# A change to a kernel

A Trainium2 kernel in raw Bass. Each change is traced through the code before it is run; then its result is given, and at the end why.

## The inputs

From the reference program:

~~~python
kernel_name = 'mk_audio_tower_d1_tok_audfeat2048_r4_5f5965'
~~~

The reference program's inputs, by name, type and shape:

~~~text
x: float32 [64, 250, 64]
L0_tok_W: float32 [1024, 512]
L0_tok_b: float32 [512]
L0_tok_g1: float32 [1024]
L0_tok_b1: float32 [1024]
L0_tok_g2: float32 [512]
L0_tok_b2: float32 [512]
L0_attn_Wq: float32 [512, 512]
L0_attn_Wk: float32 [512, 512]
L0_attn_Wv: float32 [512, 512]
L0_attn_Wo: float32 [512, 512]
L0_attn_gamma: float32 [32]
L0_attn_beta: float32 [32]
L0_ffn_gate_w: float32 [64, 512]
L0_ffn_w_gate: float32 [64, 512, 352]
L0_ffn_w_up: float32 [64, 512, 352]
L0_ffn_w_down: float32 [64, 352, 512]
L0_ffn_sw_gate: float32 [512, 704]
L0_ffn_sw_up: float32 [512, 704]
L0_ffn_sw_down: float32 [704, 512]
~~~

## The kernel

This version passes the check below. Parts that the changes do not touch are left out, as marked.

~~~python
from contextlib import ExitStack
import concourse.bass as bass
from concourse import mybir
ALU = mybir.AluOpType
ACT = mybir.ActivationFunctionType
AX = mybir.AxisListType
F32 = mybir.dt.float32
F16 = mybir.dt.float16
U32 = mybir.dt.uint32
P = 128
SEQ = 15
TILE = 8 * SEQ
EPS_TOK, EPS = 1e-6, 1e-5
TOP = 6
CAP = 64
BANK = 512
def build(nc, x, w_tok, b_tok, g1, b1, g2, b2, wq_t, wk_t, wv_t, wo_t, gamma, beta, gate_t,
          w_gate, w_up, w_down, sw_gate, sw_up, sw_down, out):
    TOK, IN = x.shape
    HID = w_tok.shape[1]
    TILES = TOK // TILE
    PAIRS = TILES // 2
    KI, KH = IN // P, HID // P
    D = gamma.shape[0]
    HEADS = HID // D
    E, _, I = w_gate.shape
    IC = [(c * P, min(P, I - c * P)) for c in range(-(-I // P))]
    SI = sw_gate.shape[1]
    ROW = HID + E
    ALL = TOK + CAP
    HALF = PAIRS * TILE
    EPAIRS = E // 2
    ROUND = 4
    ROUNDS = EPAIRS // ROUND
    SPAN = 32
    SH = SI // 2
    HC = [(c * P, min(P, SH - c * P)) for c in range(-(-SH // P))]
    assert ROUNDS == TILES and SH <= BANK
    table = nc.dram_tensor("table", [ALL, ROW], F32).ap()
    ctx = ExitStack()
    with ctx:
        def sb(name, shape, dt=F32):
            return ctx.enter_context(nc.sbuf_tensor(name, shape, dt))
        start = {}
        def sem(name, first=0):
            s = ctx.enter_context(nc.semaphore(name))
            start[name] = first
            return s
        def done(eng, s, n, each=1):
            eng.wait_ge(s, (n + 1) * each + start[s.name])
        def reusable(eng, s, n, depth):
            assert start[s.name] >= depth
            eng.wait_ge(s, n + 1 + start[s.name] - depth)
        def held(eng, s, value, carrier):
            eng.wait_ge(s, value)
            eng.sem_inc(carrier, 1)
        bank = [ctx.enter_context(nc.psum_tensor(f"bank{i}", [P, BANK], F32)) for i in range(8)]
        H = sb("H", [TILE, TILES, HID])
# ... lines 59 to 61 left out
        GU = 2 * KH * I
        WD = 2 * len(IC) * HID
        def ring_slot(t):
            d = t[:, 0:WD].rearrange("p (e c n) -> p e c n", e=2, c=len(IC))
            g = t[:, WD:WD + GU].rearrange("p (e c i) -> p e c i", e=2, c=KH)
            u = t[:, WD + GU:RING].rearrange("p (e c i) -> p e c i", e=2, c=KH)
            return g, u, d
        RING = 2 * GU + WD
        ring0 = sb("ring0", [P, RING])
        WORDS = KI * HID + 4 * KH * HID
        wmem = sb("wmem", [P, WORDS])
        wt = wmem[:, 0:KI * HID].rearrange("p (c n) -> p c n", c=KI)
        def attn_w(i):
            a = KI * HID + i * KH * HID
            return wmem[:, a:a + KH * HID].rearrange("p (c n) -> p c n", c=KH)
        wq, wk, wv, wo = (attn_w(i) for i in range(4))
        assert KH * SI <= KI * HID and KH * SI + 2 * len(HC) * HID <= 3 * KH * HID
        swg = wmem[:, 0:KH * SI].rearrange("p (c n) -> p c n", c=KH)
        swu = wmem[:, KI * HID:KI * HID + KH * SI].rearrange("p (c n) -> p c n", c=KH)
# ... lines 81 to 84 left out
        WORK = 21300
# ... lines 86 to 88 left out
        def carve(part, words):
            a = work_words[part]
            work_words[part] += words
            assert work_words[part] <= WORK - (2 * GU if part == 0 else RING), (part, work_words)
            return work[:, a:a + words]
        oh = carve(0, CAP * E // 2).bitcast(F16).rearrange("p (h s a) -> p h s a", h=2, s=CAP)
        slot_no = carve(0, CAP * EPAIRS // 2).bitcast(F16).rearrange("p (s a) -> p s a", s=CAP)
        listed = carve(0, 2 * BANK)
        b2r = carve(0, HID)
# ... lines 98 to 105 left out
        DENSE_EARLY = work_words[0]
# ... lines 107 to 141 left out
        FAR = 1024.0
        CHOICE_FLOOR = -87.3
        logits_now = sb("logits_now", [TILE, E])
        choice = sb("choice", [TILE, E])
        best = sb("best", [TILE, 8])
        besti = sb("besti", [TILE, 8], U32)
        bestf = sb("bestf", [TILE, 8])
        expert_no = sb("expert_no", [TILE, E])
        equal = sb("equal", [TILE, E, TOP])
        mask = sb("mask", [TILE, E], F16)
        before = sb("before", [TILE, E], F16)
        place = sb("place", [TILE, 2, EPAIRS], F16)
        upper = sb("upper", [TILE, TILE], F16)
        ones_b = sb("ones_b", [TILE, TILE], F16)
        token_no = sb("token_no", [TILE, SPAN], F16)
        own_slot = sb("own_slot", [P, SPAN])
        empty_row = sb("empty_row", [P, 1])
        out_half = sb("out_half", [P, 1])
        rowsum = sb("rowsum", [TILE, TILES])
        token = sb("token", [P, EPAIRS])
        row_f = sb("row_f", [P, EPAIRS])
        row_in = sb("row_in", [P, EPAIRS], U32)
        row_out = sb("row_out", [P, EPAIRS], U32)
        list_in = sb("list_in", [P, ROUND], U32)
        list_out = sb("list_out", [P, ROUND], U32)
        w_now = sb("w_now", [P, ROUND])
        w_tok_in = sem("w_tok_in")
        w_qkv_in = sem("w_qkv_in")
        w_o_in = sem("w_o_in")
        small_in = sem("small_in")
        rows_in = sem("rows_in")
        x_in = sem("x_in")
        carry_p = sem("carry_p")
        carry_v = sem("carry_v")
        consts = sem("consts")
        consts_v = sem("consts_v")
        x_st = sem("x_st"); x_mv = sem("x_mv"); x_sd = sem("x_sd"); x_rs = sem("x_rs")
        x_n = sem("x_n")
        x_tp = sem("x_tp")
        x_ev = sem("x_ev")
        h_mm = sem("h_mm", 1)
        h_add = sem("h_add", 1)
        h_st = sem("h_st"); h_mv = sem("h_mv"); h_sd = sem("h_sd"); h_rs = sem("h_rs")
        h_nm = sem("h_nm"); h_g = sem("h_g"); h_b = sem("h_b")
        a_st = sem("a_st"); a_mv = sem("a_mv"); a_sd = sem("a_sd"); a_rs = sem("a_rs")
        a_ok = sem("a_ok")
        a_tp = sem("a_tp", 1)
        a_ev = sem("a_ev")
        qkv_mm = sem("qkv_mm", 3)
        v_ev = sem("v_ev")
        qk_g = sem("qk_g")
        qk_b = sem("qk_b")
        qk_s = sem("qk_s"); qk_m = sem("qk_m"); qk_c = sem("qk_c")
        qk_sq = sem("qk_sq"); qk_v = sem("qk_v", 1); qk_sd = sem("qk_sd"); qk_r = sem("qk_r")
        qk_ok = sem("qk_ok")
        qk_tp = sem("qk_tp", 2)
        k_ev = sem("k_ev", 2)
        q_ev = sem("q_ev", 2)
        s_mm = sem("s_mm", 4)
        s_sq = sem("s_sq", 4)
        s_ok = sem("s_ok")
        pv_mm = sem("pv_mm", 1)
        z_add = sem("z_add"); z_inv = sem("z_inv")
        o_ok = sem("o_ok", 2)
        o_mm = sem("o_mm", 1)
        r_add = sem("r_add")
        r_st = sem("r_st"); r_mv = sem("r_mv"); r_sd = sem("r_sd"); r_rs = sem("r_rs")
        x2_ok = sem("x2_ok")
        x2_out = sem("x2_out")
        x2_tp = sem("x2_tp", 1)
        x2_ev = sem("x2_ev")
        lg_mm = sem("lg_mm", 1)
        lg_ev = sem("lg_ev", 2)
        x2T_ev = sem("x2T_ev", 2)
        sw_in = sem("sw_in")
        zero_out = sem("zero_out")
        rt = sem("rt")
        place_mm = sem("place_mm")
        idx_mm = sem("idx_mm", 1)
        list_add = sem("list_add", 3)
        rt_exp = sem("rt_exp")
        sc = sem("sc")
        score_out = sem("score_out")
        ls = sem("ls")
        h_out = sem("h_out")
        PIECES = 7
        w_in = [[sem(f"w_in{i}_{k}") for k in range(PIECES)] for i in range(2)]
        xg_in = [sem(f"xg_in{i}") for i in range(ROUND)]
        w_cp = sem("w_cp")
        xg_tp = sem("xg_tp", 2)
        xg_ev = sem("xg_ev", 1)
        g_mm = sem("g_mm", 2)
        u_mm = sem("u_mm", 2)
        silu = sem("silu", 2)
        h_ok = sem("h_ok", 1)
        h_tp = sem("h_tp", 2)
        hT_ev = sem("hT_ev", 1)
        y_mm = sem("y_mm", 2)
        y_ev = sem("y_ev", 1)
        added = sem("added")
        added_all = sem("added_all", 4)
        sx_cp = sem("sx_cp")
        sgu_mm = sem("sgu_mm")
        s_silu = sem("s_silu")
        sh_ok = sem("sh_ok")
        sh_tp = sem("sh_tp", 2)
        shT_ev = sem("shT_ev", 1)
        sy_mm = sem("sy_mm", 1)
        sy_ev = sem("sy_ev", 1)
        s_added = sem("s_added", 1)
        list_cp = sem("list_cp")
        list_out_cp = sem("list_out_cp")
        mem_zero = sem("mem_zero")
        merged = sem("merged")
        def tile_rows(a, t, c):
            return a[bass.ds(t * TILE, TILE), :].rearrange("t (c q) -> t c q", c=c)
        gamma_row = gamma.rearrange("(a d) -> a d", a=1)
        beta_row = beta.rearrange("(a d) -> a d", a=1)
        def piece(sp, i, k, pair):
            g, u, d = wring[i]
            n = I // P
            if k < 4:
                w, src, h = ((g, w_gate), (u, w_up))[k // 2] + (k % 2,)
                to, of = w[:, h], src[bass.ds(2 * pair + h, 1)].rearrange("e (p c) i -> p (e c) i", p=P)
            elif k < 6:
                h = k - 4
                to = d[:, h, 0:n, :]
                of = w_down[bass.ds(2 * pair + h, 1), 0:n * P, :].rearrange("e (c p) n -> p (e c) n", p=P)
            else:
                to = d[0:I - n * P, :, n, :]
                of = w_down[bass.ds(2 * pair, 2), n * P:I, :].rearrange("e p n -> p e n")
            sp.dma_start(to, of).then_inc(w_in[i][k], 16)
        def load_pair(sp, i, pair):
            for k in range(PIECES):
                piece(sp, i, k, pair)
        AHEAD = 3
        def load_pair_again(sp, i, pair, turn_no):
            for k in range(PIECES):
                if k in (0, 2):
                    done(sp, (g_mm, None, u_mm)[k], pair)
                if k == 4:
                    done(sp, y_mm, pair)
                j, before = (i, turn_no + 1) if k >= AHEAD else (1 - i, turn_no + i)
                sp.wait_ge(w_in[j][(k - AHEAD) % PIECES], 16 * before + 16)
                piece(sp, i, k, pair + 2)
        def heads(v):
            return v[0:TILE, :].rearrange("p (h d) -> p h d", d=D)
        def bcast_head(r):
            return r[:, :].unsqueeze(1).to_broadcast([TILE, HEADS, D])
        def per_head(s):
            return s.unsqueeze(2).to_broadcast([TILE, 2 * HEADS, D])
        RT_MASK, RT_PLACE, RT_ONE_HOT, RT_STEPS = 8, 9, 11, 12
        RT_CHOICE = 3
        LISTED = 5
        ZEROED = 16 * (2 + ALL // (2 * P))
        block = ctx.enter_context(nc.Block())
        @block.sync
        def _(sp):
            sp.dma_start(xin[0:TILE], tile_rows(x, 0, KI)).then_inc(x_in, 16)
            sp.dma_start(g1c[:, :], g1).then_inc(small_in, 16)
            sp.dma_start(b1c[:, :], b1).then_inc(small_in, 16)
            for c in (0, KI // 2):
                sp.dma_start(wt[:, c:c + KI // 2, :],
                             w_tok[c * P:(c + KI // 2) * P, :].rearrange("(c p) n -> p c n", p=P))\
                    .then_inc(w_tok_in, 16)
            sp.dma_start(b_row[0:TILE, :], b_tok.to_broadcast([TILE, HID])).then_inc(rows_in, 16)
            sp.dma_start(g2r[0:TILE, :], g2.to_broadcast([TILE, HID])).then_inc(rows_in, 16)
            sp.dma_start(b2r[0:TILE, :], b2.to_broadcast([TILE, HID])).then_inc(rows_in, 16)
            sp.dma_start(gam[:, :], gamma_row.to_broadcast([TILE, D])).then_inc(rows_in, 16)
            sp.dma_start(bet[:, :], beta_row.to_broadcast([TILE, D])).then_inc(rows_in, 16)
            done(sp, x_tp, 0)
            sp.dma_start(xin[0:TILE], tile_rows(x, 1, KI)).then_inc(x_in, 16)
            for w, s in ((wq, wq_t), (wk, wk_t), (wv, wv_t)):
                sp.dma_start(w, s.rearrange("(p c) n -> p c n", p=P)).then_inc(w_qkv_in, 16)
            sp.dma_start(wo, wo_t.rearrange("(c p) n -> p c n", p=P)).then_inc(w_o_in, 16)
            sp.dma_start(gt[:, :, :], gate_t.rearrange("(p c) n -> p c n", p=P)).then_inc(w_o_in, 16)
            load_pair(sp, 0, 0)
            def dense_turn(t, more):
                if more:
                    done(sp, x_tp, t + 1)
                    sp.dma_start(xin[0:TILE], tile_rows(x, t + 2, KI)).then_inc(x_in, 16)
                done(sp, r_add, t)
                sp.dma_start(out[bass.ds(t * TILE, TILE), :].rearrange("t (a n) -> t a n", a=1),
                             H[:, bass.ds(t, 1), :]).then_inc(h_out, 16)
                done(sp, x2_ok, t)
                sp.dma_start(table[bass.ds(t * TILE, TILE), 0:HID].rearrange("t (c q) -> t c q", c=KH),
                             x2[0:TILE]).then_inc(x2_out, 16)
            dense_turn(0, True)
            sp.wait_ge(zero_out, ZEROED)
            for k in range(4):
                piece(sp, 1, k, 1)
            with sp.Fori(1, TILES - 2) as t:
                dense_turn(t, True)
            done(sp, h_mm, TILES - 1)
            sp.dma_start(swg, sw_gate.rearrange("(p c) n -> p c n", p=P)).then_inc(sw_in, 16)
            dense_turn(TILES - 2, False)
            done(sp, qkv_mm, 3 * TILES - 1)
            sp.dma_start(swu, sw_up.rearrange("(p c) n -> p c n", p=P)).then_inc(sw_in, 16)
            for h in range(2):
                a, n, c = h * SH, SH // P, h * len(HC)
                sp.dma_start(swd[:, c:c + n, :], sw_down[a:a + n * P, :].rearrange("(c p) n -> p c n", p=P))\
                    .then_inc(sw_in, 16)
                sp.dma_start(swd[0:SH - n * P, c + n, :], sw_down[a + n * P:a + SH, :]).then_inc(sw_in, 16)
            done(sp, o_mm, TILES - 1)
            for k in range(4, PIECES):
                piece(sp, 1, k, 1)
            dense_turn(TILES - 1, False)
            sp.wait_ge(sc, 3)
            sp.dma_start(table[0:TOK, HID:ROW].rearrange("(t p) e -> p t e", p=TILE), logits[:, :, :])\
                .then_inc(score_out, 16)
            with sp.Fori(0, EPAIRS // 2 - 1) as j:
                for i in range(2):
                    load_pair_again(sp, i, 2 * j + i, j)
            sp.wait_ge(merged, 16)
        @block.gpsimd
        def _(pool):
            def pool_done(s, n):
                held(pool, s, n + 1 + start[s.name], carry_p)
            for s in (added_all, s_added):
                pool.sem_inc(s, start[s.name])
            nc.gpsimd.memset(ident[:, :], 0.0)
            nc.gpsimd.memset(seen[:, :], 1.0)
            nc.gpsimd.memset(upper[:, :], 1.0).then_inc(consts, 1)
            pool.wait_ge(consts, 1)
            nc.gpsimd.affine_select(out=ident[:, :], in_=ident[:, :], compare_op=ALU.not_equal, fill=1.0,
                                    base=0, pattern=[[-1, P]], channel_multiplier=1).then_inc(consts, 1)
            nc.gpsimd.affine_select(out=upper[:, :], in_=upper[:, :], compare_op=ALU.is_gt, fill=0.0,
                                    base=0, pattern=[[1, TILE]], channel_multiplier=-1).then_inc(consts, 1)
            v = seen[:, :].rearrange("k (b i) -> k b i", i=SEQ)
            for n, (pat, base, cm) in enumerate((([[-SEQ, TILE // SEQ], [0, SEQ]], 0, 1),
                                                 ([[SEQ, TILE // SEQ], [0, SEQ]], SEQ - 1, -1),
                                                 ([[SEQ, TILE // SEQ], [1, SEQ]], 0, -1))):
                nc.gpsimd.affine_select(out=v, in_=v, compare_op=ALU.is_ge, fill=0.0, base=base,
                                        pattern=pat, channel_multiplier=cm).then_inc(consts, 1)
                pool.wait_ge(consts, 4 + n)
            nc.gpsimd.iota(expert_no[:, :], pattern=[[1, E]], base=0, channel_multiplier=0,
                           allow_small_or_imprecise_dtypes=True)
            nc.gpsimd.iota(token_no[:, :], pattern=[[0, SPAN]], base=1, channel_multiplier=1,
                           allow_small_or_imprecise_dtypes=True)
            nc.gpsimd.iota(empty_row[:, :], pattern=[[0, 1]], base=TOK + 1, channel_multiplier=1,
                           allow_small_or_imprecise_dtypes=True)
            nc.gpsimd.iota(slot_no[0:TILE], pattern=[[1, CAP], [0, EPAIRS]], base=-int(FAR), channel_multiplier=0,
                           allow_small_or_imprecise_dtypes=True)
            nc.gpsimd.memset(before[:, :], 0.0)
            nc.gpsimd.memset(listed, 0.0)
            nc.gpsimd.memset(qB, 0.0).then_inc(consts, 1)
            pool.wait_ge(rows_in, 80)
            def add_beta(t):
                for b in range(2):
                    pool_done(qk_g, 2 * t + b)
                    half = qk[0:TILE, b * HID:(b + 1) * HID].rearrange("p (h d) -> p h d", d=D)
                    nc.gpsimd.tensor_tensor(half, half, bcast_head(bet), ALU.add).then_inc(qk_b, 1)
            def mask_scores(t):
                for g in range(KH):
                    pool_done(s_sq, t * KH + g)
                    v4 = att[0:TILE, g, :].rearrange("p (j q) -> p j q", j=4)
                    nc.gpsimd.tensor_tensor(v4, v4, seen[:, :].unsqueeze(1).to_broadcast([TILE, 4, TILE]),
                                            ALU.mult).then_inc(s_ok, 1)
            pool.wait_ge(w_o_in, 32)
            nc.gpsimd.memset(zeros, 0.0).then_inc(mem_zero, 1)
            pool.wait_ge(mem_zero, 1)
            pool.dma_start(table[TOK:ALL, :], zeros[0:CAP, 0:ROW]).then_inc(zero_out, 16)
            pool.dma_start(out[TOK:ALL, :], zeros[0:CAP, 0:HID]).then_inc(zero_out, 16)
            for a in range(ALL, 2 * ALL, 2 * P):
                pool.dma_start(out[a:a + 2 * P, :].rearrange("(p r) n -> p (r n)", p=P), zeros).then_inc(zero_out, 16)
            add_beta(0)
            with pool.Fori(0, TILES - 1) as t:
                mask_scores(t)
                add_beta(t + 1)
            mask_scores(TILES - 1)
            def gather(q, pair):
                pool_done(list_cp, pair)
                nc.gpsimd.indirect_dma_start(
                    out=xg[q], out_offset=None, in_=table,
                    in_offset=bass.IndirectOffsetOnAxis(ap=list_in[:, q:q + 1], axis=0),
                    bounds_check=ALL - 1, oob_is_err=True).then_inc(xg_in[q], 16)
            def gather_again(q, pair):
                pool_done(xg_tp, pair - ROUND)
                pool_done(w_cp, pair - ROUND)
                gather(q, pair)
            def add_shared(t, pairs):
                pool_done(sy_ev, t)
                pool.dma_start(out[bass.ds(t * TILE, TILE), :], s_y[0:TILE, :], accum_op=ALU.add).then_inc(added, 16)
                held(pool, added, 16 * (pairs + t) + 16, carry_p)
                pool.sem_inc(s_added, 1)
            def expert_turn(q, pair, r, more):
                shared = q == ROUND - 1 and (not isinstance(pair, int) or r + 1 < TILES)
                if shared:
                    add_shared(r + 1, pair)
                tiles = r + 1 + shared
                pool_done(y_ev, pair)
                pool_done(list_out_cp, pair)
                nc.gpsimd.indirect_dma_start(
                    out=out, out_offset=bass.IndirectOffsetOnAxis(ap=list_out[:, q:q + 1], axis=0),
                    in_=ys[q], in_offset=None, bounds_check=2 * ALL - 1, oob_is_err=True,
                    compute_op=ALU.add).then_inc(added, 16)
                if more:
                    gather_again((q + 1) % ROUND, pair + ROUND + 1)
                held(pool, added, 16 * (pair + tiles) + 16, carry_p)
                pool.sem_inc(added_all, 1)
            pool.wait_ge(x2_out, 16 * TILES)
            pool.wait_ge(score_out, 16)
            pool.wait_ge(zero_out, ZEROED)
            for q in range(ROUND):
                gather(q, q)
            gather_again(0, ROUND)
            pool.wait_ge(h_out, 16 * TILES)
            add_shared(0, 0)
            with pool.Fori(0, ROUNDS - 2) as r:
                for q in range(ROUND):
                    expert_turn(q, ROUND * r + q, r, True)
            for pair in range(EPAIRS - 2 * ROUND, EPAIRS):
                expert_turn(pair % ROUND, pair, pair // ROUND, pair + ROUND + 1 < EPAIRS)
            pool.dma_start(out[0:TOK, :].rearrange("(p r) n -> p (r n)", p=TOK // 8),
                           out[ALL:ALL + TOK, :].rearrange("(p r) n -> p (r n)", p=TOK // 8),
                           accum_op=ALU.add, max_dma_last_dim=4 * HID).then_inc(merged, 16)
            pool.wait_ge(merged, 16)
        @block.scalar
        def _(act_):
            for s in (k_ev, s_sq, lg_ev, x2T_ev, silu, xg_ev, y_ev, shT_ev, sy_ev):
                act_.sem_inc(s, start[s.name])
            def by_chunk(b, n=KH):
                return b[:, 0:n * TILE].rearrange("p (c q) -> p c q", c=n)
            def root(k, before, after, t, e):
                done(act_, before, t)
                nc.scalar.activation(sd[:, k:k + 1], mv[:, k, 1:2], ACT.Sqrt, bias=e[0:TILE, 0:1])\
                    .then_inc(after, 1)
            def patches_turned(t):
                done(act_, x_tp, t)
                reusable(act_, h_mm, t, 1)
                for c in range(KI):
                    ins = nc.scalar.activation(xT[:, c, :], by_chunk(bank[4 + c // 4])[:, c % 4, :], ACT.Identity,
                                               bias=b1c[:, c:c + 1], scale=g1c[:, c:c + 1])
                ins.then_inc(x_ev, 1)
            def a_turned(t):
                done(act_, a_tp, t)
                reusable(act_, qkv_mm, 3 * t + 2, 3)
                nc.scalar.copy(aT, by_chunk(bank[3])).then_inc(a_ev, 1)
            def v_taken(t):
                done(act_, qkv_mm, 3 * t + 2)
                if not isinstance(t, int) or t:
                    done(act_, pv_mm, t - 1)
                nc.scalar.copy(vv[0:TILE, :], bank[6][0:TILE, :]).then_inc(v_ev, 1)
            def qk_squared(t):
                done(act_, qk_c, t)
                reusable(act_, qk_v, t, 1)
                nc.scalar.activation(sq[0:TILE, :], qk[0:TILE, :], ACT.Square).then_inc(qk_sq, 1)
            def qk_root(t):
                done(act_, qk_v, t)
                nc.scalar.activation(hsd[:, :], hvar[:, :], ACT.Sqrt, bias=eps[0:TILE, 0:1], scale=1.0 / D)\
                    .then_inc(qk_sd, 1)
            def k_turned(t):
                done(act_, qk_tp, 2 * t)
                reusable(act_, s_mm, 4 * t + 3, 4)
                for b in range(2, 4):
                    nc.scalar.copy(qB[D * b:D * b + D, :, b, :], by_chunk(bank[0])[D * b:D * b + D])
                done(act_, qk_tp, 2 * t + 1)
                nc.scalar.copy(kT, by_chunk(bank[1])).then_inc(k_ev, 1)
            def scores_squared(t, groups):
                for g in groups:
                    done(act_, s_mm, t * KH + g)
                    nc.scalar.activation(att[0:TILE, g, :], bank[4 + g % 3][0:TILE, 0:4 * TILE],
                                         ACT.Square, scale=float(D) ** -0.5).then_inc(s_sq, 1)
            def x2_turned(t):
                done(act_, x2_tp, t)
                reusable(act_, lg_mm, t, 1)
                nc.scalar.copy(x2_now, by_chunk(bank[3])).then_inc(x2_ev, 1)
            def x2_kept(t):
                nc.scalar.copy(X2T[:, :, bass.ds(t * TILE, TILE)], by_chunk(bank[3])).then_inc(x2T_ev, 1)
            def logits_taken(t):
                done(act_, lg_mm, t)
                nc.scalar.copy(logits_now[:, :], bank[3][0:TILE, 0:E]).then_inc(lg_ev, 1)
            def dense_turn(t, first=False, last=False, more=True):
                k_turned(t)
                if not first:
                    x2_turned(t - 1)
                    x2_kept(t - 1)
                scores_squared(t, (0,))
                if not last:
                    root(1, h_mv, h_sd, t + 1, eps_tok)
                scores_squared(t, (1, 2, 3))
                if not first:
                    logits_taken(t - 1)
                if not last:
                    root(2, a_mv, a_sd, t + 1, eps)
                    a_turned(t + 1)
                if more:
                    root(0, x_mv, x_sd, t + 2, eps_tok)
                if not last:
                    v_taken(t + 1)
                if more:
                    patches_turned(t + 2)
                if not last:
                    qk_squared(t + 1)
                    qk_root(t + 1)
# ... lines 537 to 549 left out
            dense_turn(0, first=True)
            with act_.Fori(1, TILES - 2) as t:
                dense_turn(t)
            dense_turn(TILES - 2, more=False)
            dense_turn(TILES - 1, last=True, more=False)
            x2_turned(TILES - 1)
            x2_kept(TILES - 1)
# ... lines 557 to 559 left out
            def turned(q, pair):
                done(act_, xg_tp, pair)
                reusable(act_, u_mm, pair, 2)
                nc.scalar.copy(xgT[q % 2], bank[2][:, :].rearrange("p (c q) -> p c q", c=KH)).then_inc(xg_ev, 1)
            def gated(q, pair):
                done(act_, g_mm, pair)
                reusable(act_, h_tp, pair, 2)
                nc.scalar.activation(act[q % 2], bank[0][:, 0:I], ACT.Silu).then_inc(silu, 1)
            def result(q, pair):
                done(act_, y_mm, pair)
                reusable(act_, added_all, pair, ROUND)
                nc.scalar.copy(ys[q], bank[4][:, :]).then_inc(y_ev, 1)
            def s_gated(t, h):
                done(act_, sgu_mm, 2 * t + h)
                reusable(act_, sh_tp, 2 * t + h, 2)
                nc.scalar.activation(s_a[0:TILE, h, :], bank[5][0:TILE, 0:SH], ACT.Silu).then_inc(s_silu, 1)
            def s_turned(t, h):
                done(act_, sh_tp, 2 * t + h)
                reusable(act_, sy_mm, t, 1)
                full = SH // P
                c = h * len(HC)
                nc.scalar.copy(s_hT[:, c:c + full, :],
                               bank[7][:, 0:full * TILE].rearrange("p (c q) -> p c q", q=TILE))
                nc.scalar.copy(s_hT[0:SH - full * P, c + full, :],
                               bank[7][0:SH - full * P, full * TILE:(full + 1) * TILE]).then_inc(shT_ev, 1)
            def s_result(t):
                done(act_, sy_mm, t)
                reusable(act_, s_added, t, 1)
                nc.scalar.copy(s_y[0:TILE, :], bank[5][0:TILE, :]).then_inc(sy_ev, 1)
            def expert_turn(q, p, r):
                if not isinstance(p, int) or p + 1 < EPAIRS:
                    gated(q + 1, p + 1)
                if q == ROUND - 1 and (not isinstance(p, int) or r + 1 < TILES):
                    s_result(r + 1)
                if not isinstance(p, int) or p + 2 < EPAIRS:
                    turned(q + 2, p + 2)
                result(q, p)
                if isinstance(p, int) and r + 1 >= TILES:
                    return
                if q == 0:
                    s_gated(r + 1, 0)
                elif q == 1:
                    s_turned(r + 1, 0)
                    s_gated(r + 1, 1)
                elif q == 2:
                    s_turned(r + 1, 1)
            s_gated(0, 0)
# ... lines 607 to 612 left out
            s_result(0)
            with act_.Fori(0, ROUNDS - 1) as r:
                for q in range(ROUND):
                    expert_turn(q, ROUND * r + q, r)
            for q in range(ROUND):
                expert_turn(q, EPAIRS - ROUND + q, ROUNDS - 1)
        @block.vector
        def _(v):
# ... lines 621 to 626 left out
            def patch_stats(t):
                held(v, x_in, 16 * t + 16, carry_v)
                for b in range(2):
                    ins = nc.vector.bn_stats(st_x[:, b, :], xin[0:TILE, b * KI // 2:(b + 1) * KI // 2, :]
                                             .rearrange("p c q -> p (c q)"))
                ins.then_inc(x_st, 1)
                held(v, x_st, t + 1, carry_v)
                nc.vector.bn_aggr(mv[:, 0, :], st_x[:, :, :].rearrange("p a b -> p (a b)")).then_inc(x_mv, 1)
            def norm_stats(k, t, s_in, s_st, s_mv):
                held(v, s_in, t + 1 + start[s_in.name], carry_v)
                nc.vector.bn_stats(st_h[:, k - 1, :], H[:, bass.ds(t, 1), :].rearrange("p a n -> p (a n)"))\
                    .then_inc(s_st, 1)
                held(v, s_st, t + 1, carry_v)
                nc.vector.bn_aggr(mv[:, k, :], st_h[:, k - 1, :]).then_inc(s_mv, 1)
            def inverse(k, t, s_sd, s_rs):
                done(v, s_sd, t)
                nc.vector.reciprocal(rs[:, k:k + 1], sd[:, k:k + 1]).then_inc(s_rs, 1)
                done(v, s_rs, t)
            def normed(k, to, of):
                return nc.vector.tensor_scalar(to, of, mv[:, k, 0:1], rs[:, k:k + 1], ALU.subtract, ALU.mult)
            def patch_norm(t):
                inverse(0, t, x_sd, x_rs)
                normed(0, xin[0:TILE], xin[0:TILE]).then_inc(x_n, 1)
            def chunks(view):
                return view.rearrange("p a (q c) -> p (a c) q", c=KH)
            def token_row(t):
                done(v, h_mm, t)
                row = H[:, bass.ds(t, 1), :]
                nc.vector.tensor_tensor(row, bank[2][0:TILE, :].unsqueeze(1), b_row[0:TILE, :].unsqueeze(1),
                                        ALU.add).then_inc(h_add, 1)
# ... lines 657 to 669 left out
            def q_turned(t):
                done(v, qk_tp, 2 * t)
                reusable(v, s_mm, 4 * t + 3, 4)
                for b in range(2):
                    ins = nc.vector.tensor_copy(qB[D * b:D * b + D, :, b, :],
                                                bank[0][D * b:D * b + D, 0:4 * TILE].rearrange("p (g q) -> p g q", g=KH))
                ins.then_inc(q_ev, 1)
            def divided(t):
                done(v, pv_mm, t)
                reusable(v, o_ok, t, 1)
                nc.vector.tensor_scalar(zi, bank[2][:, 0:4 * TILE], EPS, None, ALU.add).then_inc(z_add, 1)
                done(v, z_add, t)
                nc.vector.reciprocal(zi, zi).then_inc(z_inv, 1)
                done(v, z_inv, t)
                reusable(v, o_mm, t, 1)
                nc.vector.tensor_tensor(oT.rearrange("p c q -> p (c q)"), bank[7][:, 0:4 * TILE], zi, ALU.mult)\
                    .then_inc(o_ok, 1)
            def by_gamma(t, b):
                done(v, qkv_mm, 3 * t + b)
                reusable(v, qk_tp, 2 * t + b, 2)
                nc.vector.tensor_tensor(
                    qk[0:TILE, b * HID:(b + 1) * HID].rearrange("p (h d) -> p h d", d=D),
                    bank[4 + b][0:TILE, :].rearrange("p (h d) -> p h d", d=D),
                    gam[:, :].unsqueeze(1).to_broadcast([TILE, HEADS, D]), ALU.mult).then_inc(qk_g, 1)
            def qk_centred(t):
                done(v, qk_b, 2 * t + 1)
                nc.vector.tensor_reduce(hsum[:, :], heads(qk), AX.X, ALU.add).then_inc(qk_s, 1)
                done(v, qk_s, t)
                nc.vector.tensor_scalar(hsum[:, :], hsum[:, :], 1.0 / D, None, ALU.mult).then_inc(qk_m, 1)
                done(v, qk_m, t)
                nc.vector.tensor_tensor(heads(qk), heads(qk), per_head(hsum[:, :]), ALU.subtract).then_inc(qk_c, 1)
            def qk_variance(t):
                done(v, qk_sq, t)
                nc.vector.tensor_reduce(hvar[:, :], heads(sq), AX.X, ALU.add).then_inc(qk_v, 1)
            def qk_scaled(t):
                done(v, qk_sd, t)
                nc.vector.reciprocal(hsd[:, :], hsd[:, :]).then_inc(qk_r, 1)
                done(v, qk_r, t)
                nc.vector.tensor_tensor(heads(qk), heads(qk), per_head(hsd[:, :]), ALU.mult).then_inc(qk_ok, 1)
            def residual(t):
                done(v, o_mm, t)
                row = H[:, bass.ds(t, 1), :]
                nc.vector.tensor_tensor(row, bank[3][0:TILE, :].unsqueeze(1), row, ALU.add).then_inc(r_add, 1)
                norm_stats(3, t, r_add, r_st, r_mv)
            def x2_norm(t):
                inverse(3, t, r_sd, r_rs)
                reusable(v, x2_tp, t, 1)
                if not isinstance(t, int) or t:
                    v.wait_ge(x2_out, 16 * t)
                normed(3, x2[0:TILE], chunks(H[:, bass.ds(t, 1), :])).then_inc(x2_ok, 1)
            def routed(t, n):
                return RT_STEPS * t + n
            def route_mask(t):
# ... lines 723 to 725 left out
                nc.vector.tensor_scalar(logits[:, bass.ds(t, 1), :], logits_now[:, :].unsqueeze(1), best[:, 0:1],
                                        None, ALU.subtract).then_inc(rt, 1)
                nc.vector.tensor_scalar(choice[:, :], logits_now[:, :], best[:, 0:1], CHOICE_FLOOR,
                                        ALU.subtract, ALU.max).then_inc(rt, 1)
# ... lines 730 to 741 left out
            def route_place(t):
                done(v, place_mm, t)
                nc.vector.scalar_tensor_tensor(place[:, :, :].rearrange("p h a -> p a h"),
                                               mask[:, :].rearrange("p (a h) -> p a h", h=2), -FAR,
                                               bank[7][0:TILE, 0:E].rearrange("p (a h) -> p a h", h=2),
                                               ALU.mult, ALU.add).then_inc(rt, 1)
                nc.vector.tensor_tensor(before[:, :], before[:, :], mask[:, :], ALU.add).then_inc(rt, 1)
                v.wait_ge(rt, routed(t, RT_PLACE))
                reusable(v, idx_mm, t, 1)
                for h in range(2):
                    ins = nc.vector.tensor_tensor(oh[0:TILE, h], slot_no[0:TILE],
                                                  place[:, h:h + 1, :].to_broadcast([TILE, CAP, EPAIRS]), ALU.is_equal)
                ins.then_inc(rt, 1)
            def route_list(t):
                done(v, idx_mm, t)
                for b in range(2):
                    part = listed[:, b * BANK:(b + 1) * BANK]
                    ins = nc.vector.tensor_tensor(part, part, bank[b][:, :], ALU.add)
                ins.then_inc(list_add, 1)
                nc.vector.tensor_scalar(token_no[:, :], token_no[:, :], float(TILE), None, ALU.add).then_inc(rt, 1)
            def columns(t):
                done(v, s_mm, TILES * KH - 1)
                nc.vector.tensor_copy(s_x, X2T[:, :, bass.ds(t * TILE, TILE)]).then_inc(sx_cp, 1)
            def s_gated(t, h):
                done(v, s_silu, 2 * t + h)
                nc.vector.tensor_tensor(s_a[0:TILE, h, :], s_a[0:TILE, h, :], bank[6][0:TILE, 0:SH], ALU.mult)\
                    .then_inc(sh_ok, 1)
            def dense_turn(t, first=False, last=False, more=True):
                q_turned(t)
                if not last:
                    token_row(t + 1)
                    token_norm(t + 1)
                if not first:
                    route_mask(t - 1)
                if last:
                    columns(0)
                divided(t)
                if more:
                    patch_stats(t + 2)
                if not last:
                    by_gamma(t + 1, 0)
                if more:
                    patch_norm(t + 2)
                if not last:
                    by_gamma(t + 1, 1)
                if not first:
                    route_place(t - 1)
                if not last:
                    qk_centred(t + 1)
                if not last:
                    qk_variance(t + 1)
                residual(t)
                if not last:
                    qk_scaled(t + 1)
                x2_norm(t)
# ... lines 797 to 814 left out
            v.wait_ge(consts, 7)
            nc.vector.tensor_scalar(empty_row[CAP:P, :], empty_row[CAP:P, :], float(-CAP), None, ALU.add)
            dense_turn(0, first=True)
            with v.Fori(1, TILES - 2) as t:
                dense_turn(t)
            dense_turn(TILES - 2, more=False)
            dense_turn(TILES - 1, last=True, more=False)
            by_tile = [TILE, TILES, E]
            route_mask(TILES - 1)
# ... lines 824 to 833 left out
            done(v, list_add, TILES - 1)
            mine = listed.rearrange("p (s a) -> p s a", a=EPAIRS)
            nc.vector.tensor_tensor(mine, mine, own_slot[:, :].unsqueeze(2).to_broadcast([P, SPAN, EPAIRS]), ALU.mult)\
                .then_inc(ls, 1)
            v.wait_ge(ls, 1)
# ... lines 839 to 844 left out
            v.wait_ge(ls, 4)
            nc.vector.tensor_scalar(row_in[:, :], row_f[:, :], -1.0, None, ALU.add)
            nc.vector.tensor_scalar(row_out[:, :], row_f[:, :], out_half[:, 0:1], None, ALU.add).then_inc(ls, 1)
            v.wait_ge(ls, LISTED)
            def take_list(q, pair):
                nc.vector.tensor_copy(list_in[:, q:q + 1], row_in[:, bass.ds(pair, 1)]).then_inc(list_cp, 1)
            def gated(q, pair, r, more):
# ... lines 852 to 860 left out
                done(v, silu, pair)
                done(v, u_mm, pair)
                done(v, w_cp, pair)
                nc.vector.scalar_tensor_tensor(act[i], act[i], w_now[:, q:q + 1], bank[1][:, 0:I],
                                               ALU.mult, ALU.mult).then_inc(h_ok, 1)
            def turned(q, pair):
                i = q % 2
                done(v, h_tp, pair)
                reusable(v, y_mm, pair, 2)
                full = I // P
                nc.vector.tensor_copy(hT[i][:, 0:full, :], bank[3][:, 0:full * P].rearrange("p (c q) -> p c q", c=full))
                nc.vector.tensor_copy(hT[i][0:I - full * P, full, :], bank[3][0:I - full * P, full * P:(full + 1) * P])\
                    .then_inc(hT_ev, 1)
                reusable(v, added_all, pair, ROUND)
                nc.vector.tensor_copy(list_out[:, q:q + 1], row_out[:, bass.ds(pair, 1)]).then_inc(list_out_cp, 1)
            def expert_turn(q, p, r):
                looped = not isinstance(p, int)
                turned(q, p)
                if looped or p + 1 < EPAIRS:
                    gated((q + 1) % ROUND, p + 1, r + (q + 1) // ROUND, looped or p + 1 + ROUND < EPAIRS)
                if q < 2 and (looped or r + 1 < TILES):
                    s_gated(r + 1, q)
                if q == 1 and (looped or r + 2 < TILES):
                    columns(r + 2)
            for q in range(ROUND):
# ... lines 886 to 888 left out
            gated(0, 0, 0, True)
            with v.Fori(0, ROUNDS - 2) as r:
                for q in range(ROUND):
                    expert_turn(q, ROUND * r + q, r)
            for p in range(EPAIRS - 2 * ROUND, EPAIRS):
                expert_turn(p % ROUND, p, p // ROUND)
        @block.tensor
        def _(pe):
            for s in (h_mm, a_tp, qkv_mm, qk_tp, s_mm, pv_mm, o_mm, x2_tp, lg_mm, idx_mm, xg_tp,
                      g_mm, u_mm, h_tp, y_mm, sh_tp, sy_mm):
                pe.sem_inc(s, start[s.name])
            id_t = ident[0:TILE, 0:TILE]
            def turned(b, of, n=KH):
                for c in range(n):
                    ins = pe.transpose(b[:, c * TILE:(c + 1) * TILE], of[0:TILE, c, :], id_t)
                return ins
            def product(b, of, w, n=KH, cols=HID):
                for c in range(n):
                    ins = pe.matmul(b[0:TILE, 0:cols], of[:, c, :], w[:, c, :], start=(c == 0), stop=(c == n - 1))
                return ins
            def patches(t):
                done(pe, x_n, t)
                for b in range(2):
                    if not isinstance(t, int) or t >= 2:
                        done(pe, qk_g, 2 * (t - 1) + b)
                    ins = turned(bank[4 + b], xin[:, 4 * b:4 * b + 4])
                ins.then_inc(x_tp, 1)
            def tokens(t, chunks=(0, KI)):
                if chunks[0] == 0:
                    done(pe, x_ev, t)
                    reusable(pe, h_add, t, 1)
                    if not isinstance(t, int) or t >= 2:
                        done(pe, o_ok, t - 2)
                for c in range(*chunks):
                    ins = pe.matmul(bank[2][0:TILE, :], xT[:, c, :], wt[:, c, :], start=(c == 0), stop=(c == KI - 1),
                                    skip_group_check=True)
                if chunks[1] == KI:
                    ins.then_inc(h_mm, 1)
            def a_columns(t):
                done(pe, a_ok, t)
                reusable(pe, lg_ev, t, 2)
                turned(bank[3], a_n).then_inc(a_tp, 1)
            def routed(t, n):
                return RT_STEPS * t + n
            def queue_places(t):
                pe.wait_ge(rt, routed(t, RT_MASK))
                if not isinstance(t, int) or t + 1 < TILES:
                    done(pe, o_ok, t + 1)
                pe.matmul(bank[7][0:TILE, 0:E], upper[:, :], mask[:, :], start=True, stop=False)
                pe.matmul(bank[7][0:TILE, 0:E], ones_b[:, :], before[:, :], start=False, stop=True)\
                    .then_inc(place_mm, 1)
            def slot_lists(t):
                pe.wait_ge(rt, routed(t, RT_ONE_HOT))
                for b in range(2):
                    for g in range(P // SPAN):
                        first = SPAN * (g % 2) + SPAN // 2 * b
                        ins = pe.matmul(bank[b][SPAN * g:SPAN * g + SPAN, :], token_no[:, :],
                                        oh[0:TILE, g // 2, first:first + SPAN // 2, :].rearrange("p s a -> p (s a)"),
                                        start=True, stop=True, skip_group_check=True, tile_position=(0, SPAN * g))
                ins.then_inc(idx_mm, 1)
            def qkv(t, route=None):
                done(pe, a_ev, t)
                reusable(pe, s_sq, t * KH + 3, 4)
                for b, w in enumerate((wq, wk, wv)):
                    product(bank[4 + b], aT, w).then_inc(qkv_mm, 1)
                    if b == 1 and route is not None:
                        queue_places(route)
            def qk_columns(t):
                done(pe, qk_ok, t)
                if not isinstance(t, int) or t >= 2:
                    done(pe, list_add, t - 2)
                turned(bank[0], qk[:, 0:HID].rearrange("p (c q) -> p c q", c=KH)).then_inc(qk_tp, 1)
                turned(bank[1], qk[:, HID:2 * HID].rearrange("p (c q) -> p c q", c=KH)).then_inc(qk_tp, 1)
            def scores(t):
                done(pe, q_ev, t)
                done(pe, k_ev, t)
                done(pe, v_ev, t)
                for g in range(KH):
                    if g == 3:
                        done(pe, s_sq, t * KH)
                    pe.matmul(bank[4 + g % 3][0:TILE, 0:4 * TILE], kT[:, g, :],
                              qB[:, g, :, :].rearrange("p j q -> p (j q)"), start=True, stop=True)\
                        .then_inc(s_mm, 1)
            def heads_sums(t, last):
                reusable(pe, o_ok, t, 1)
                if not last:
                    done(pe, h_add, t + 1)
                for g in range(KH):
                    if g == KH - 1 and not last:
                        a_columns(t + 1)
                    done(pe, s_ok, t * KH + g)
# ... lines 980 to 988 left out
                ins.then_inc(pv_mm, 1)
            def attention_out(t, last):
                done(pe, o_ok, t)
                if last:
                    done(pe, lg_ev, t - 1)
                product(bank[3], oT, wo).then_inc(o_mm, 1)
            def x2_columns(t):
                done(pe, x2_ok, t)
                turned(bank[3], x2).then_inc(x2_tp, 1)
            def gate_logits(t):
                done(pe, x2_ev, t)
                done(pe, x2T_ev, t)
                product(bank[3], x2_now, gt, cols=E).then_inc(lg_mm, 1)
            def s_gate_up(t, h):
                if h == 0:
                    done(pe, sx_cp, t)
                    reusable(pe, sy_ev, t, 1)
                else:
                    done(pe, sh_ok, 2 * t)
                for b, w in ((5, swg), (6, swu)):
                    for c in range(KH):
                        ins = pe.matmul(bank[b][0:TILE, 0:SH], s_x[:, c, :], w[:, c, h * SH:(h + 1) * SH],
                                        start=(c == 0), stop=(c == KH - 1))
                ins.then_inc(sgu_mm, 1)
            def s_inner(t, h):
                done(pe, sh_ok, 2 * t + h)
                reusable(pe, shT_ev, 2 * t + h, 1)
                for c, (a, w) in enumerate(HC):
                    ins = pe.transpose(bank[7][0:w, c * TILE:(c + 1) * TILE], s_a[0:TILE, h, a:a + w], id_t)
                ins.then_inc(sh_tp, 1)
            def s_down(t, h):
                done(pe, shT_ev, 2 * t + h)
                for c, (a, w) in enumerate(HC):
                    k = h * len(HC) + c
                    ins = pe.matmul(bank[5][0:TILE, :], s_hT[0:w, k, :], swd[0:w, k, :],
                                    start=(k == 0), stop=(k == 2 * len(HC) - 1))
                if h:
                    ins.then_inc(sy_mm, 1)
            def dense_turn(t, first=False, last=False, more=True):
                if not first and not last:
                    tokens(t + 1, (0, KI - 1))
                qk_columns(t)
                if not first and not last:
                    tokens(t + 1, (KI - 1, KI))
                if not first:
                    x2_columns(t - 1)
                scores(t)
                if not first:
                    gate_logits(t - 1)
                heads_sums(t, last)
                if not last:
                    qkv(t + 1, None if first else t - 1)
                    if more:
                        patches(t + 2)
                    attention_out(t, last)
                    if not first:
                        slot_lists(t - 1)
                else:
                    done(pe, s_sq, TILES * KH - 1)
                    pe.wait_ge(sw_in, 96)
                    s_gate_up(0, 0)
                    attention_out(t, last)
                    queue_places(t - 1)
                    slot_lists(t - 1)
# ... lines 1053 to 1063 left out
            dense_turn(0, first=True)
            with pe.Fori(1, TILES - 2) as t:
                dense_turn(t)
            dense_turn(TILES - 2, more=False)
            dense_turn(TILES - 1, last=True)
            x2_columns(TILES - 1)
            gate_logits(TILES - 1)
            queue_places(TILES - 1)
            slot_lists(TILES - 1)
            def rows(q, pair, r):
                pe.wait_ge(xg_in[q], 16 * r + 16)
                reusable(pe, xg_ev, pair, 1)
                for c in range(KH):
                    ins = pe.transpose(bank[2][:, c * P:(c + 1) * P], xg[q][:, c * P:(c + 1) * P], ident[:, :])
                ins.then_inc(xg_tp, 1)
            def gate_up(q, pair, turn_no):
                i = q % 2
                done(pe, xg_ev, pair)
                reusable(pe, h_ok, pair, 1)
                for b, w, s in ((0, wring[i][0], g_mm), (1, wring[i][1], u_mm)):
                    for h in range(2):
                        pe.wait_ge(w_in[i][2 * b + h], 16 * turn_no + 16)
                    for c in range(KH):
                        for h in range(2):
                            ins = pe.matmul(bank[b][CAP * h:CAP * h + CAP, 0:I], xgT[i][:, c, CAP * h:CAP * h + CAP],
                                            w[:, h, c, :], start=(c == 0), stop=(c == KH - 1))
                    ins.then_inc(s, 1)
            def inner(q, pair):
                done(pe, h_ok, pair)
                reusable(pe, hT_ev, pair, 1)
                for c, (a, w) in enumerate(IC):
                    ins = pe.transpose(bank[3][0:w, c * P:(c + 1) * P], act[q % 2][:, a:a + w], ident[:, :])
                ins.then_inc(h_tp, 1)
            def down(q, pair, turn_no):
                i = q % 2
                for k in range(4, PIECES):
                    pe.wait_ge(w_in[i][k], 16 * turn_no + 16)
                done(pe, hT_ev, pair)
                reusable(pe, y_ev, pair, 1)
                for c, (a, w) in enumerate(IC):
                    for h in range(2):
                        ins = pe.matmul(bank[4][CAP * h:CAP * h + CAP, :], hT[i][0:w, c, CAP * h:CAP * h + CAP],
                                        wring[i][2][0:w, h, c, :], start=(c == 0), stop=(c == len(IC) - 1))
                ins.then_inc(y_mm, 1)
            def expert_turn(q, p, r):
                looped = not isinstance(p, int)
                if looped or p + 1 < EPAIRS:
                    gate_up(q + 1, p + 1, 2 * r + (q + 1) // 2)
                if q == ROUND - 1 and (looped or r + 1 < TILES):
                    s_down(r + 1, 1)
                inner(q, p)
                if looped or p + 2 < EPAIRS:
                    rows((q + 2) % ROUND, p + 2, r + (q + 2) // ROUND)
                down(q, p, 2 * r + q // 2)
                if q == ROUND - 1:
                    pass
                elif looped or r + 1 < TILES:
                    if q == 0:
                        s_gate_up(r + 1, 0)
                    elif q == 1:
                        s_inner(r + 1, 0)
                        s_gate_up(r + 1, 1)
                    else:
                        s_inner(r + 1, 1)
                        s_down(r + 1, 0)
# ... lines 1129 to 1136 left out
            s_down(0, 1)
            with pe.Fori(0, ROUNDS - 1) as r:
                for q in range(ROUND):
                    expert_turn(q, ROUND * r + q, r)
            for q in range(ROUND):
                expert_turn(q, EPAIRS - ROUND + q, ROUNDS - 1)
_INS = ['x', 'w_tok', 'b_tok', 'g1', 'b1', 'g2', 'b2', 'wq_t', 'wk_t', 'wv_t', 'wo_t', 'gamma', 'beta', 'gate_t',
        'w_gate', 'w_up', 'w_down', 'sw_gate', 'sw_up', 'sw_down']
def layout(inputs):
    import numpy as np
    a = {k: np.asarray(v) for k, v in inputs.items()}
    x = a['x']
# ... lines 1149 to 1162 left out
def kernel(**inputs):
    import concourse.bacc as _bacc
    from concourse import mybir as _mybir
    from concourse.bass_utils import run_bass_kernel_spmd as _run
    arrays, (batch, n) = layout(inputs)
    nc = _bacc.Bacc("TRN2", target_bir_lowering=False, num_devices=1)
    args = [nc.dram_tensor(f"in_{k}", arrays[k].shape, _mybir.dt.from_np(arrays[k].dtype), kind="ExternalInput").ap()
            for k in _INS]
    hid = arrays['w_tok'].shape[1]
    out = nc.dram_tensor("out_0", (2 * (batch * n + CAP), hid), _mybir.dt.float32, kind="ExternalOutput").ap()
# ... lines 1173 to 1176 left out
~~~

## The check

Each version is built for the chip and then run in the instruction-level simulator with its race detector on. The run must end, and the outputs must be finite and agree with the reference within bounds. A version can fail by a data race, a semaphore race, a deadlock, NaN or inf, wrong values, a read of memory that it has not written, or a refusal by the build. The simulator fills memory that was never written with NaN and refuses most reads of bytes that still belong to an earlier tile. The race detector takes semaphore waits and drains, with what follows from them, as order. Queue order serves between TensorE's matmuls and transposes, except in the row-tile case below; on another engine it does not order a compute instruction's write after an earlier compute instruction's read, whatever the distance. It also counts as data races, when nothing orders them, two engines on one PSUM bank and 32-partition quadrant, reads included; two matmuls from different row tiles of one tiling mode into one bank and quadrant; and two Pool instructions in which different Q7 cores both read or both write the same 16 partitions, the cores being counted from each operand's start partition. A wait on an engine's compute instruction covers its earlier compute instructions. Most reads of SBUF or PSUM bytes last written under another tensor's name are refused, padding included.

## Change 1, to the kernel above

~~~diff
--- before.py
+++ after.py
@@ -275,15 +275,16 @@
             for k in range(PIECES):
                 piece(sp, i, k, pair)
         AHEAD = 3
-        def load_pair_again(sp, i, pair, turn_no):
-            for k in range(PIECES):
-                if k in (0, 2):
-                    done(sp, (g_mm, None, u_mm)[k], pair)
-                if k == 4:
-                    done(sp, y_mm, pair)
-                j, before = (i, turn_no + 1) if k >= AHEAD else (1 - i, turn_no + i)
-                sp.wait_ge(w_in[j][(k - AHEAD) % PIECES], 16 * before + 16)
-                piece(sp, i, k, pair + 2)
+        def load_again(sp, slot, pieces, pair, turn_no):
+            for k in pieces:
+                if k in (0, 2, 4):
+                    done(sp, (g_mm, None, u_mm, None, y_mm)[k], pair - 2)
+                if k < AHEAD:
+                    sp.wait_ge(w_in[slot][PIECES - AHEAD + k], 16 * turn_no)
+                else:
+                    j, n = (slot, turn_no) if k < 4 else (1 - slot, turn_no + slot)
+                    sp.wait_ge(w_in[j][k - AHEAD], 16 * n + 16)
+                piece(sp, slot, k, pair)
         def heads(v):
             return v[0:TILE, :].rearrange("p (h d) -> p h d", d=D)
         def bcast_head(r):
@@ -349,9 +350,17 @@
             sp.wait_ge(sc, 3)
             sp.dma_start(table[0:TOK, HID:ROW].rearrange("(t p) e -> p t e", p=TILE), logits[:, :, :])\
                 .then_inc(score_out, 16)
-            with sp.Fori(0, EPAIRS // 2 - 1) as j:
-                for i in range(2):
-                    load_pair_again(sp, i, 2 * j + i, j)
+            gate_and_up, down = range(0, 4), range(4, PIECES)
+            load_again(sp, 0, gate_and_up, 2, 1)
+            with sp.Fori(0, EPAIRS // 2 - 2) as j:
+                load_again(sp, 1, gate_and_up, 2 * j + 3, j + 1)
+                load_again(sp, 0, down, 2 * j + 2, j + 1)
+                load_again(sp, 0, gate_and_up, 2 * j + 4, j + 2)
+                load_again(sp, 1, down, 2 * j + 3, j + 1)
+            last = EPAIRS // 2 - 1
+            load_again(sp, 1, gate_and_up, EPAIRS - 1, last)
+            load_again(sp, 0, down, EPAIRS - 2, last)
+            load_again(sp, 1, down, EPAIRS - 1, last)
             sp.wait_ge(merged, 16)
         @block.gpsimd
         def _(pool):
~~~

### Trace

1. The diff, hunk by hunk.
   - Hunk 1 replaces `load_pair_again(sp, i, pair, turn_no)` by `load_again(sp, slot, pieces, pair, turn_no)`. `pair` is now the pair being loaded, so consumer waits use `pair - 2`. It touches `w_in[0..1][0..6]`, `g_mm`, `u_mm`, `y_mm`, and the two weight slots `wring[0]`, `wring[1]`.
   - Hunk 2 replaces the loop of whole-pair loads by a peeled sequence. Gate-and-up of pair 2 comes first, then a loop of four half loads per trip, then three half loads after the loop. All of it is on the SP queue, and no buffer is added.

2. Sizes. `listed` has `2 * BANK` = 1024 words and is rearranged as `"p (s a) -> p s a", a=EPAIRS`; its multiplier is broadcast to `[P, SPAN, EPAIRS]` with `SPAN = 32`. So EPAIRS = 32. `assert ROUNDS == TILES` with ROUND = 4 gives 8 rounds. `last = EPAIRS // 2 - 1` = 15.
   The Fori bound is exclusive: the dense loop `Fori(1, TILES - 2)` is followed by explicit turns TILES - 2 and TILES - 1. The new loop therefore runs j = 0..13.

3. Does each pair get each piece exactly once?
   - Slot 0 gate-and-up: pair 0 initially, pair 2 in the peel, pairs 2j + 4 = 4..30 in the loop. That is 16 loads.
   - Slot 1 gate-and-up: pair 1 initially, 2j + 3 = 3..29, then 31. That is 16 loads.
   - Slot 0 down: pair 0, 2j + 2 = 2..28, then 30. Slot 1 down: pair 1, 3..29, then 31.
   Coverage is complete. Each `piece` adds 16 to its own semaphore, so every `w_in[i][k]` can end at 16 * 16 = 256 and no higher. The only printed increment is `.then_inc(w_in[i][k], 16)` inside `piece`.

4. Are slots overwritten before their readers finish? Piece 0 waits `done(sp, g_mm, pair - 2)`, and piece 1 follows it on the same queue. The gate matmuls read both halves, and the last of them carries `g_mm`, so piece 1 is covered too. Pieces 2 and 3 stand behind `u_mm`, pieces 4 to 6 behind `y_mm`. For pair 2 that is pair 0, the previous tenant of slot 0; for pair 31 it is pair 29. The Trainium skill's TensorE page says matmuls start and complete in program order, so the last matmul's increment covers the earlier ones. Closed.

5. Can two loads of one piece be in flight on one semaphore? Load n + 1 of piece k follows a `g_mm`, `u_mm` or `y_mm` wait, and PE reached that matmul only after `pe.wait_ge(w_in[i][...], 16 * turn_no + 16)`. For example, `down` waits on all of pieces 4 to 6 before `y_mm`. The previous 16 have therefore landed and been observed before the next issue, which is what the DMA page asks with its warning about two DMAs sharing a semaphore. Closed.

6. Does the new interleaving block PE in the middle? PE's `expert_turn` runs `gate_up(p + 1)`, `inner(p)`, `rows(p + 2)`, `down(p)`.
   - Peel: gate-and-up of pair 2 needs g_mm and u_mm of pair 0, which need only initial loads.
   - j = 0: pair 3 gate-and-up needs g_mm(1) and u_mm(1), which PE issues in turn 0 from initial loads. Pair 2 down needs y_mm(0), issued later in the same turn. Pair 4 gate-and-up needs g_mm(2), whose weights were loaded in the peel. Pair 3 down needs y_mm(1), with initial down weights.
   - j = 13: gate-and-up 29, down 28, gate-and-up 30, down 29 need pairs 27, 26, 28 and 27 respectively. gate_up(28) uses weights loaded at j = 12 and follows down(26) on PE, which uses down 26 from j = 12. No cycle.

7. Throttle waits for k < 3: `sp.wait_ge(w_in[slot][PIECES - AHEAD + k], 16 * turn_no)`. The peel with turn_no = 1 waits `w_in[0][4..6]` for 16, met by the initial load. At j = 0, slot 1 turn 1 waits `w_in[1][4..6]` for 16, met by the pieces issued before the last dense turn. At j = 13, slot 0 turn 15 waits for 240, which is the 15th down load of slot 0 (turn 14, pair 28), issued just before. After the loop, slot 1 turn 15 waits for 240, the down load of pair 29. All are met.

8. Throttle wait for k = 3: `j, n = (slot, turn_no)` waits `w_in[slot][0]` for 16 * turn_no + 16, the piece 0 issued three pieces earlier in the same call. At turn 15 it is 256, which is reached.

9. Throttle waits for k = 4..6: `j, n = (1 - slot, turn_no + slot)`, then `w_in[j][k - AHEAD]` with index 1..3.
   - Slot 0, turn t: `w_in[1][1..3]` for 16t + 16, the slot 1 gate-and-up of the same turn, issued just before. At j = 0, t = 1: 32, met. After the loop, t = 15: 256, met by the gate-and-up of pair 31.
   - Slot 1, turn t in the loop: `w_in[0][1..3]` for 16(t + 1) + 16. At j = 0, t = 1: 48, the third slot 0 gate-and-up (pair 4), issued just before. At j = 13, t = 14: 256, the gate-and-up of pair 30. Met.

10. Does the last call keep the same relation? It is `load_again(sp, 1, down, EPAIRS - 1, last)`, so slot = 1, turn_no = 15, k = 4. First `done(sp, y_mm, 29)`, which is reachable since the down weights of 29 were loaded at j = 13. Then j = 0 and n = 15 + 1 = 16, so the wait is `w_in[0][1] >= 16 * 16 + 16` = 272. Step 3 puts the final value of `w_in[0][1]` at 256: the gate-and-up of a pair 32 would be needed, and none exists. The loop's formula assumes that the next slot 0 gate-and-up stands between, and in the epilogue it does not. SP stops there.

11. Does the stop hold the run? The pieces 4 to 6 of pair 31 are never issued. PE's `down(3, 31, 15)` waits `w_in[1][4]` for 256, which stays at 240. Hence y_mm(31), y_ev(31), the last scatter and `merged` never come, and SP's `sp.wait_ge(merged, 16)` is not reached either. The unseen parts of `gated` and the others do not issue these SP loads.

12. Weighing. Coverage, slot reuse and semaphore reuse all close, so no race is expected on the way. The fault in step 10 is met on every schedule: a wait for 272 on a semaphore that tops out at 256. The forecast is a hang at the end of the expert phase.

Verdict before the run: it deadlocks (chance of passing: 2 in 100).

### Result

The version deadlocked.

~~~text
DeadlockException: Deadlock detected!
simulate(): machine quiescent with 5 timeline(s) still parked — deadlock:
  The program has branches, so an instruction said to be still to come may never run.
  Core 0: SP is stuck at I-284 (DMACopy, kernel.py:273): w_in0_1 (Sem180) is 256 and must be >= 272. Everything found on this core that adds to it has run; SP I-244 (DMACopy, kernel.py:273) is the last in program order.
  Core 0: PL is stuck at I-680 (EventSemaphore, just before kernel.py:443): y_ev (Sem207) is 32 and must be >= 33. ACT I-1092 (TensorCopy, kernel.py:580) would add 1, but comes 1 instruction after I-1091, where ACT is stuck.
  Core 0: PE is stuck at I-3031 (EventSemaphore, just before kernel.py:1114): w_in1_4 (Sem190) is 240 and must be >= 256. SP I-284 (DMACopy, kernel.py:273) would add 16, but SP is stuck at it.
  Core 0: DVE is stuck at I-3049 (EventSemaphore, just after kernel.py:884): barrier_Pool_Activation_PE_DVE_SP_release (Sem97) is 0 and must be >= 1. PL I-3054 (EventSemaphore) would add 4, but comes 10 instructions after I-680, where PL is stuck.
  Core 0: ACT is stuck at I-1091 (EventSemaphore, just before kernel.py:580): y_mm (Sem206) is 33 and must be >= 34. PE I-3038 (Matmult, kernel.py:1114) would add 1, but comes 7 instructions after I-3031, where PE is stuck.
~~~

## Trying a fix

Step 10 found this fault. SP's stop at I-284 is the wait of piece 4 of pair 31, where `w_in0_1` is 256 and 272 is asked. PE's stop at `w_in1_4` 240 against 256 is step 11's, and the ACT, PL and DVE stops follow from it.

~~~diff
--- before.py
+++ after.py
@@ -276,5 +276,5 @@
                 piece(sp, i, k, pair)
         AHEAD = 3
-        def load_again(sp, slot, pieces, pair, turn_no):
+        def load_again(sp, slot, pieces, pair, turn_no, after_down=False):
             for k in pieces:
                 if k in (0, 2, 4):
@@ -282,4 +282,6 @@
                 if k < AHEAD:
                     sp.wait_ge(w_in[slot][PIECES - AHEAD + k], 16 * turn_no)
+                elif after_down:
+                    sp.wait_ge(w_in[1 - slot][k], 16 * turn_no + 16)
                 else:
                     j, n = (slot, turn_no) if k < 4 else (1 - slot, turn_no + slot)
@@ -361,5 +363,5 @@
             load_again(sp, 1, gate_and_up, EPAIRS - 1, last)
             load_again(sp, 0, down, EPAIRS - 2, last)
-            load_again(sp, 1, down, EPAIRS - 1, last)
+            load_again(sp, 1, down, EPAIRS - 1, last, after_down=True)
             sp.wait_ge(merged, 16)
         @block.gpsimd
~~~

Before the last call stand pieces 4 to 6 of pair 30, the 16th down loads of slot 0. The new waits ask `w_in[0][4..6]` for 16 * 15 + 16 = 256, which those loads reach, so the throttle of three pieces stays. No later load adds to these semaphores. All other calls keep their waits, and the `y_mm` wait still guards the slot. The remaining risk is a fault after the old stop, which looks small. Chance of passing: 96 in 100.

The patched version passed the check.

The pass confirms that the three tail waits can be met and that the old stop hid no further fault the check can see; the version was not run on a chip. The patch cures the fault and gives up no part of the change, keeping the throttle of three pieces. Passing `last - 1` as `turn_no` in the last call would also end the hang, but its waits for 256 are already met there, so they would hold nothing back.

## Why change 1 failed

A wait for at least a count ends only if the increments that are issued can reach it. In the kernel before the change, `load_pair_again` used cross-slot waits only for pieces 0 to 2, and their highest target was 16 * 15 + 16 = 256, on slot 0 loads that the same trip had already issued.

A chip would hang as well (not run): no instruction supplies the increment, and the Trainium skill's debugging page lists unsatisfiable semaphore waits as a cause of hangs.

The trace in hindsight. The trace reached the real cause, and step 10 decided it with the total counted in step 3. Step 11 holds too.

Step 11's sentence about "The unseen parts of `gated` and the others" speaks of left-out lines; the message supports it, since it names the stopped SP load as what would add to `w_in1_4`. The reading of EPAIRS as 32 in step 2 is borne out by the target of 34 on `y_mm`, its start of 2 plus 32. The absence of races in steps 4 and 5 is not settled by a run that deadlocked; the patched version's pass supports it in the simulator.

To carry over. When a load loop is software-pipelined and its tail peeled, evaluate each throttle wait in the peeled calls with their real turn numbers, and compare its target with the total that all issued loads can add to that semaphore.
